# Transformer block: gated delta-rule attention, cross-attention, top-two mixture of experts

A Trainium2 kernel in Tile, and a series of changes to it. Each change is traced through the code, then its result is given.

The kernel keeps the activations of eight 128-token slabs, four batches each, in the SBUF tiles `xs` and passes them through a gated delta-rule attention, a cross-attention and an eight-expert feed-forward layer. In the first stage the generators `project`, `prepare`, `invert` and `scan` are resumed in turn by `interleave`, so that their instructions alternate in the code. TensorE writes every product to one of eight PSUM banks under the tag `bank`; ScalarE and VectorE drain the banks, and GpSimd does masks, scalings and powers in SBUF. Pools with a fixed slot count per tag hold the intermediates, and when all slots of its tag are held, a new tile waits at its first write until an earlier tile of its tag has had its last use. The recurrent `state` tiles, the `halo` tile and `xs` carry data from one step to the next, ordered by the dependencies on those tiles.

## The kernel

This version passes the check below.

~~~python
from contextlib import ExitStack
import numpy as np
import concourse.bass as bass
import concourse.tile as tile
from concourse import mybir
from concourse._compat import with_exitstack
F32 = mybir.dt.float32
I32 = mybir.dt.int32
AF = mybir.ActivationFunctionType
ALU = mybir.AluOpType
AX = mybir.AxisListType
PSUM = bass.MemoryType.PSUM
P = 128
B, T, D = 4, 1024, 256
NS = T // P
KC = D // P
H, HK, HV = 4, 64, 128
DV = H * HV
NCH = (2 * D + DV) // P
NQK = 2 * D // P
KCONV = 4
HALO = KCONV - 1
XH, XD, SC = 16, 64, 77
XC = XH * XD // P
NE, FF = 8, 512
FC = FF // P
EPS = 1e-5
LEVELS = (2, 4, 8, 16, 32, 64)
C_LNW, C_LNB = 0, KC
C_CONV = 2 * KC
C_XQ = C_CONV + NCH * KCONV
C_XK = C_XQ + 1
C_GB = C_XK + 1
C_UB = C_GB + NE * FC
NCOLS = C_UB + NE * FC
R_ALOG, R_DT, R_NW = 0, H, 2 * H
NROWS = 2 * H + HV
K_ID, K_LE, K_GT, K_NGE, K_ONE, K_M1, K_M1T = range(7)
K_LEV = 7
NSQ = K_LEV + len(LEVELS)
N_POS, N_PART, N_HEAD = 0, SC, SC + 1
N_LT = N_HEAD + 2
NNARROW = N_LT + NE * NE
def _consts():
    k = np.arange(P)[:, None]
    c = np.arange(P)[None, :]
    def level(m):
        return (k // m == c // m + 1) & ((c // m) % 2 == 0)
    sq = np.zeros((NSQ, P, P), np.float32)
    sq[K_ID] = k == c
    sq[K_LE] = k <= c
    sq[K_GT] = k > c
    sq[K_NGE] = -1.0 * (c >= k)
    sq[K_ONE] = 1.0
    sq[K_M1] = level(1)
    sq[K_M1T] = level(1).T
    for n, m in enumerate(LEVELS):
        sq[K_LEV + n] = level(m)
    narrow = np.zeros((P, NNARROW), np.float32)
    narrow[:, N_POS : N_POS + SC] = np.arange(SC)
    narrow[:, N_PART] = np.arange(P)
    narrow[:, N_HEAD : N_HEAD + 2] = k // XD == np.arange(2)
    e = np.arange(NE)
    narrow[:, N_LT:] = (e[None, :] < e[:, None]).reshape(-1)
    return np.ascontiguousarray(sq.transpose(1, 0, 2)), narrow
@with_exitstack
def kernel_body(ctx: ExitStack, tc: tile.TileContext, a: dict, out: bass.AP):
    nc = tc.nc
    mm = nc.tensor.matmul
    def bc(ap, shape):
        return ap.to_broadcast(shape)
    const = ctx.enter_context(tc.tile_pool(name="const", bufs=1))
    keep = ctx.enter_context(tc.tile_pool(name="keep", bufs=1))
    ps_pool = ctx.enter_context(tc.tile_pool(name="ps", bufs=8, space=PSUM))
    def bank(name):
        return ps_pool.tile([P, 512], F32, tag="bank", name=name)
    sq = const.tile([P, NSQ, P], F32, name="sq")
    nc.sync.dma_start(out=sq, in_=a["consts"])
    nw = const.tile([P, NNARROW], F32, name="nw")
    nc.sync.dma_start(out=nw, in_=a["narrow"])
    cols = const.tile([P, NCOLS], F32, name="cols")
    nc.sync.dma_start(out=cols, in_=a["cols"])
    rows = const.tile([P, NROWS], F32, name="rows")
    nc.sync.dma_start(out=rows, in_=a["rows"])
    ident, le, gt, nge, ones = (sq[:, n, :] for n in (K_ID, K_LE, K_GT, K_NGE, K_ONE))
    nhalf = const.tile([P, XH], F32, name="nhalf")
    nc.gpsimd.memset(nhalf, -0.5)
    xs = []
    for i in range(NS):
        xt = keep.tile([P, B, D], F32, tag=f"xs{i}", name=f"xs{i}")
        nc.sync.dma_start(out=xt, in_=a["x"][:, i * P : (i + 1) * P, :].rearrange("b p d -> p b d"))
        xs.append(xt)
    def rsqrt(pool, src, n, eps, scale, name):
        r = pool.tile([P, n], F32, tag=name, name=name, bufs=4)
        nc.vector.tensor_scalar(r, src, scale, eps, ALU.mult, ALU.add)
        nc.gpsimd.tensor_tensor(r, r, nhalf[:, :n], ALU.pow)
        return r
    def layernorm(pool, dst, src, name):
        st = pool.tile([P, 6], F32, tag=f"st{name}", name=f"st{name}", bufs=4)
        mv = pool.tile([P, 2], F32, tag=f"mv{name}", name=f"mv{name}", bufs=4)
        nc.vector.bn_stats(st, src)
        nc.vector.bn_aggr(mv, st)
        r = rsqrt(pool, mv[:, 1:2], 1, EPS, 1.0, f"rs{name}")
        nc.vector.tensor_scalar(dst, src, mv[:, 0:1], r, ALU.subtract, ALU.mult)
    def interleave(*gens):
        gens = list(gens)
        while gens:
            for g in list(gens):
                if next(g, gens) is gens:
                    gens.remove(g)
    scan_scope, proj_scope = ExitStack(), ExitStack()
    wp = scan_scope.enter_context(tc.tile_pool(name="dw", bufs=1))
    wk = scan_scope.enter_context(tc.tile_pool(name="dwk", bufs=2))
    slab = scan_scope.enter_context(tc.tile_pool(name="dslab", bufs=3))
    pj = proj_scope.enter_context(tc.tile_pool(name="pj", bufs=1, side="right"))
    wqkv = pj.tile([P, KC, NCH * P], F32, name="wqkv")
    wba = pj.tile([P, KC, 2 * H], F32, name="wba")
    off = 0
    for name, n in (("L0_attn_Wq", D), ("L0_attn_Wk", D), ("L0_attn_Wv", DV)):
        nc.scalar.dma_start(
            out=wqkv[:, :, off : off + n], in_=a[name].rearrange("(c p) n -> p c n", p=P)
        )
        off += n
    nc.scalar.dma_start(out=wba, in_=a["wba"].rearrange("(c p) n -> p c n", p=P))
    wg = wp.tile([P, KC, DV], F32, name="wg")
    nc.scalar.dma_start(out=wg, in_=a["L0_attn_Wg"].rearrange("(c p) n -> p c n", p=P))
    wo = wp.tile([P, H, D], F32, name="wo")
    nc.scalar.dma_start(out=wo, in_=a["L0_attn_Wo"].rearrange("(h p) n -> p h n", p=P))
    nega = pj.tile([P, H], F32, name="nega")
    nc.scalar.activation(nega, rows[:, R_ALOG : R_ALOG + H], AF.Exp)
    nc.vector.tensor_scalar(nega, nega, 1e30, -1.0, ALU.min, ALU.mult)
    state = []
    for b in range(B):
        s = wp.tile([P, 2, 2 * HV], F32, tag=f"state{b}", name=f"state{b}")
        nc.gpsimd.memset(s, 0.0)
        state.append(s)
    halo = pj.tile([P, NCH, B, HALO], F32, name="halo")
    nc.gpsimd.memset(halo, 0.0)
    def project(i, made):
        nT = slab.tile([P, KC, B * P], F32, tag="nT", name="nT")
        nrm = []
        for b in range(B):
            n = pj.tile([P, D], F32, tag="nrm", name="nrm", bufs=4)
            layernorm(slab, n, xs[i][:, b, :], "a")
            nrm.append(n)
        for c in range(KC):
            pt = bank("pt")
            for b in range(B):
                nc.tensor.transpose(
                    pt[:, b * P : (b + 1) * P], nrm[b][:, c * P : (c + 1) * P], ident
                )
            yield
            nc.vector.tensor_scalar(
                nT[:, c, :],
                pt,
                cols[:, C_LNW + c : C_LNW + c + 1],
                cols[:, C_LNB + c : C_LNB + c + 1],
                ALU.mult,
                ALU.add,
            )
        pb = bank("pb")
        pba = pb[:, 0 : B * 2 * H].rearrange("p (b n) -> p b n", b=B)
        for b in range(B):
            for kc in range(KC):
                mm(
                    pba[:, b, :],
                    lhsT=nT[:, kc, b * P : (b + 1) * P],
                    rhs=wba[:, kc, :],
                    start=kc == 0,
                    stop=kc == KC - 1,
                )
        yield
        def small(name):
            return slab.tile([P, B, H], F32, tag=name, name=name)
        beta, za, u, s, s2, p, g = (small(n) for n in ("beta", "za", "u", "s", "s2", "p", "g"))
        nc.scalar.activation(beta, pba[:, :, 0:H], AF.Exp, scale=-1.0)
        nc.vector.tensor_tensor(
            za,
            pba[:, :, H : 2 * H],
            bc(rows[:, R_DT : R_DT + H].unsqueeze(1), [P, B, H]),
            ALU.add,
        )
        nc.vector.tensor_scalar_add(beta, beta, 1.0)
        nc.vector.reciprocal(beta, beta)
        nc.vector.scalar_tensor_tensor(u, za, -1.0, za, ALU.mult, ALU.max)
        nc.scalar.activation(u, u, AF.Exp, scale=-1.0)
        nc.vector.tensor_scalar_add(s, u, 2.0)
        nc.vector.reciprocal(s, s)
        nc.vector.tensor_tensor(s, s, u, ALU.mult)
        nc.vector.tensor_tensor(s2, s, s, ALU.mult)
        nc.vector.tensor_scalar_mul(p, s2, 1.0 / 17)
        for k in (15, 13, 11, 9, 7, 5, 3):
            nc.vector.scalar_tensor_tensor(p, p, 1.0 / k, s2, ALU.add, ALU.mult)
        nc.vector.scalar_tensor_tensor(p, p, 1.0, s, ALU.add, ALU.mult)
        nc.vector.tensor_scalar_max(za, za, 0.0)
        nc.vector.scalar_tensor_tensor(g, p, 2.0, za, ALU.mult, ALU.add)
        nc.vector.tensor_tensor(g, g, bc(nega.unsqueeze(1), [P, B, H]), ALU.mult)
        nc.vector.tensor_scalar_max(g, g, -1e30)
        pd = bank("pd")
        for n, m in enumerate((le, gt, ones)):
            mm(
                pd[:, n * B * H : (n + 1) * B * H],
                lhsT=m,
                rhs=g.rearrange("p b h -> p (b h)"),
                start=True,
                stop=True,
            )
        yield
        ex = slab.tile([P, 3, B, H], F32, tag="ex", name="ex")
        nc.scalar.activation(ex.rearrange("p n b h -> p (n b h)"), pd[:, 0 : 3 * B * H], AF.Exp)
        nb, cw, cd = (small(n) for n in ("nb", "cw", "cd"))
        nc.vector.tensor_scalar_mul(nb, beta, -1.0)
        nc.vector.tensor_scalar_mul(cw, ex[:, 0], -1.0)
        nc.vector.tensor_tensor(cd, ex[:, 1], beta, ALU.mult)
        el = slab.tile([P, B, 2], F32, tag="el", name="el")
        whole = ex[:, 2].rearrange("p b (r q) -> p b r q", q=2)
        for par in range(2):
            h0 = par * HK
            nc.vector.tensor_copy(el[h0 : h0 + HK], whole[h0 : h0 + HK, :, :, par])
        chans = []
        for c in range(NCH):
            pp = bank("pp")
            for kc in range(KC):
                mm(
                    pp,
                    lhsT=wqkv[:, kc, c * P : (c + 1) * P],
                    rhs=nT[:, kc, :],
                    start=kc == 0,
                    stop=kc == KC - 1,
                )
            yield
            pre = pj.tile([P, B, HALO + P], F32, tag="pre", name="pre", bufs=2)
            nc.gpsimd.tensor_copy(pre[:, :, 0:HALO], halo[:, c])
            nc.scalar.copy(pre[:, :, HALO:], pp.rearrange("p (b t) -> p b t", b=B))
            nc.gpsimd.tensor_copy(halo[:, c], pre[:, :, P : P + HALO])
            ch = pj.tile([P, B, P], F32, tag=f"ch{c}", name="ch", bufs=2)
            w0 = C_CONV + c * KCONV
            nc.vector.tensor_scalar_mul(ch, pre[:, :, 0:P], cols[:, w0 : w0 + 1])
            for j in range(1, KCONV):
                nc.vector.scalar_tensor_tensor(
                    ch, pre[:, :, j : j + P], cols[:, w0 + j : w0 + j + 1], ch, ALU.mult, ALU.add
                )
            nc.scalar.activation(ch, ch, AF.Silu)
            chans.append(ch)
        made.update(nT=nT, chans=chans, g=g, ex=ex, nb=nb, cw=cw, cd=cd, el=el)
    def work(name, shape, **kw):
        return wk.tile(shape, F32, tag=name, name=name, **kw)
    def scale(dst, src, by, n):
        nc.gpsimd.tensor_tensor(dst, src, bc(by.unsqueeze(2), [P, H, n]), ALU.mult)
    def prepare(b, made, t):
        g, ex, chans = made["g"], made["ex"], made["chans"]
        pt = bank("ptok")
        for c in range(NQK):
            nc.tensor.transpose(pt[:, c * P : (c + 1) * P], chans[c][:, b, :], ident)
        ee = work("ee", [P, H, 2, P])
        nc.gpsimd.tensor_tensor(
            ee[:, :, 1, :], bc(le.unsqueeze(1), [P, H, P]), bc(g[:, b, :].unsqueeze(2), [P, H, P]), ALU.mult
        )
        yield
        pt3 = pt.rearrange("p (h d) -> p h d", d=HK)
        sqr = work("sqr", [P, 2 * H, HK], bufs=3)
        nc.scalar.activation(sqr, pt3, AF.Square)
        ss = slab.tile([P, 2 * H], F32, tag="ss", name="ss", bufs=4)
        nc.vector.tensor_reduce(ss, sqr, AX.X, ALU.add)
        rr = rsqrt(slab, ss, 2 * H, 1e-6, 1.0, "rr")
        nc.gpsimd.tensor_scalar_mul(rr[:, 0:H], rr[:, 0:H], HK**-0.5)
        pe = bank("pe")
        mm(pe, lhsT=gt, rhs=ee[:, :, 1, :], start=True, stop=True)
        nc.scalar.activation(ee[:, :, 0, :], pe.rearrange("p (h t) -> p h t", h=H), AF.Exp)
        scale(ee[:, :, 0, :], ee[:, :, 0, :], made["nb"][:, b, :], P)
        nc.gpsimd.tensor_tensor(
            ee[:, :, 1, :], ee[:, :, 0, :], bc(nge.unsqueeze(1), [P, H, P]), ALU.mult
        )
        yield
        qk = work("qk", [P, 2 * H, HK])
        nc.vector.tensor_tensor(qk, pt3, bc(rr.unsqueeze(2), [P, 2 * H, HK]), ALU.mult)
        t["kw"], t["kd"] = work("kw", [P, H, HK], bufs=4), work("kd", [P, H, HK], bufs=4)
        qd = work("qd", [P, H, HK], bufs=3)
        scale(qd, qk[:, :H], ex[:, 0, b, :], HK)
        scale(t["kw"], qk[:, H:], made["cw"][:, b, :], HK)
        scale(t["kd"], qk[:, H:], made["cd"][:, b, :], HK)
        pv = bank("pv")
        for c in range(H):
            nc.tensor.transpose(pv[:, c * P : (c + 1) * P], chans[NQK + c][:, b, :], ident)
        yield
        t["vt"] = work("vt", [P, H, HV], bufs=4)
        nc.scalar.copy(t["vt"].rearrange("p h v -> p (h v)"), pv)
        pq = bank("pq")
        for r in range(2):
            for n, h0 in enumerate((H, 0)):
                nc.tensor.transpose(
                    pq[:, (2 * r + n) * P : (2 * r + n + 1) * P],
                    qk[:, h0 + 2 * r : h0 + 2 * r + 2, :].rearrange("p h d -> p (h d)"),
                    ident,
                )
        yield
        kqT = work("kqT", [P, 2, 2, P])
        nc.scalar.copy(kqT.rearrange("p r n t -> p (r n t)"), pq)
        pqd = bank("pqd")
        for r in range(2):
            nc.tensor.transpose(
                pqd[:, r * P : (r + 1) * P],
                qd[:, 2 * r : 2 * r + 2, :].rearrange("p h d -> p (h d)"),
                ident,
            )
        yield
        t["qdT"] = work("qdT", [P, 2, P], bufs=4)
        nc.scalar.copy(t["qdT"].rearrange("p r t -> p (r t)"), pqd[:, 0 : 2 * P])
        t["bp"] = bp = work("bp", [P, H, 2, P], bufs=4)
        for par in range(2):
            h0 = par * HK
            pk = bank("pk")
            for r in range(2):
                mm(
                    pk[:, r * 2 * P : (r + 1) * 2 * P],
                    lhsT=kqT[h0 : h0 + HK, r, 0, :],
                    rhs=kqT[h0 : h0 + HK, r, :, :].rearrange("p n t -> p (n t)"),
                    start=True,
                    stop=True,
                )
            yield
            nc.vector.tensor_tensor(
                bp.rearrange("p (r q) n t -> p r q (n t)", q=2)[:, :, par, :],
                pk.rearrange("p (r x) -> p r x", r=2),
                ee.rearrange("p (r q) n t -> p r q (n t)", q=2)[:, :, par, :],
                ALU.mult,
            )
    def invert(t):
        bp = t["bp"]
        pw = bank("pw")
        for h in range(H):
            nc.tensor.transpose(pw[:, h * P : (h + 1) * P], bp[:, h, 0, :], ident)
        tr = work("tr", [P, H, P], bufs=4)
        t["tt"] = tt = work("tt", [P, H, P], bufs=4)
        ib = bc(ident.unsqueeze(1), [P, H, P])
        m1, m1t = (bc(sq[:, n, :].unsqueeze(1), [P, H, P]) for n in (K_M1, K_M1T))
        nc.gpsimd.tensor_tensor(tt, bp[:, :, 0, :], m1t, ALU.mult)
        nc.gpsimd.tensor_tensor(tt, tt, ib, ALU.add)
        yield
        nc.vector.tensor_tensor(tr, pw.rearrange("p (h t) -> p h t", h=H), m1, ALU.mult)
        nc.vector.tensor_tensor(tr, tr, ib, ALU.add)
        for n, m in enumerate(LEVELS):
            def half(x, k, m=m):
                return x.rearrange("p h (j k m) -> p h j k m", k=2, m=m)[:, :, :, k, :]
            pl = bank("pl")
            for h in range(H):
                mm(
                    pl[:, h * HK : (h + 1) * HK],
                    lhsT=bp[:, h, 0, :],
                    rhs=half(tr, 0)[:, h],
                    start=True,
                    stop=True,
                )
            p1 = work("p1", [P, H, P], bufs=4)
            nc.gpsimd.memset(half(p1, 1), 0.0)
            yield
            mask = half(sq[:, K_LEV + n : K_LEV + n + 1, :], 0)
            nc.vector.tensor_tensor(
                half(p1, 0),
                pl[:, 0 : H * HK].rearrange("p (h j m) -> p h j m", h=H, m=m),
                bc(mask, [P, H, HK // m, m]),
                ALU.mult,
            )
            pu = bank("pu")
            for h in range(H):
                if m < P // 2:
                    mm(
                        pu[:, h * HK : (h + 1) * HK],
                        lhsT=tt[:, h, :],
                        rhs=half(p1, 0)[:, h],
                        start=True,
                        stop=True,
                    )
                mm(
                    pu[:, (H + h) * HK : (H + h + 1) * HK],
                    lhsT=p1[:, h, :],
                    rhs=half(tt, 1)[:, h],
                    start=True,
                    stop=True,
                )
            yield
            for k, x in ((0, tr), (1, tt)):
                if k == 1 or m < P // 2:
                    nc.vector.tensor_tensor(
                        half(x, k),
                        half(x, k),
                        pu[:, k * H * HK : (k + 1) * H * HK].rearrange(
                            "p (h j m) -> p h j m", h=H, m=m
                        ),
                        ALU.add,
                    )
    def scan(i, b, made, t):
        tt, bp, nT = t["tt"], t["bp"], made["nT"]
        pwt = bank("pwt")
        for h in range(H):
            h0 = (h % 2) * HK
            mm(
                pwt[h0 : h0 + HK, (h // 2) * P : (h // 2 + 1) * P],
                lhsT=t["kw"][:, h, :],
                rhs=tt[:, h, :],
                start=True,
                stop=True,
            )
        yield
        wt = work("qd", [P, 2, P], bufs=3)
        nc.scalar.copy(wt.rearrange("p r t -> p (r t)"), pwt[:, 0 : 2 * P])
        py = bank("py")
        for h in range(H):
            mm(
                py[:, h * HV : (h + 1) * HV],
                lhsT=tt[:, h, :],
                rhs=t["vt"][:, h, :],
                start=h == 0,
                stop=False,
            )
        for r in range(2):
            mm(
                py[:, r * 2 * HV : (r + 1) * 2 * HV],
                lhsT=wt[:, r, :],
                rhs=state[b][:, r, :],
                start=False,
                stop=r == 1,
            )
        yield
        y = work("p1", [P, H, HV], bufs=4)
        nc.vector.tensor_copy(y.rearrange("p h v -> p (h v)"), py)
        po = bank("po")
        for r in range(2):
            mm(
                po[:, r * 2 * HV : (r + 1) * 2 * HV],
                lhsT=t["qdT"][:, r, :],
                rhs=state[b][:, r, :],
                start=r == 0,
                stop=False,
            )
        for h in range(H):
            mm(
                po[:, h * HV : (h + 1) * HV],
                lhsT=bp[:, h, 1, :],
                rhs=y[:, h, :],
                start=False,
                stop=h == H - 1,
            )
        pst = bank("pst")
        for h in range(H):
            h0 = (h % 2) * HK
            mm(
                pst[h0 : h0 + HK, (h // 2) * HV : (h // 2 + 1) * HV],
                lhsT=t["kd"][:, h, :],
                rhs=y[:, h, :],
                start=True,
                stop=True,
            )
        for h in range(H):
            r, q = h // 2, h % 2
            s = state[b][q * HK : (q + 1) * HK, r, q * HV : (q + 1) * HV]
            nc.vector.scalar_tensor_tensor(
                s,
                s,
                made["el"][q * HK : (q + 1) * HK, b, r : r + 1],
                pst[q * HK : (q + 1) * HK, r * HV : (r + 1) * HV],
                ALU.mult,
                ALU.add,
            )
        yield
        po3 = po.rearrange("p (h v) -> p h v", h=H)
        osq = work("sqr", [P, H, HV], bufs=3)
        nc.scalar.activation(osq, po3, AF.Square)
        so = slab.tile([P, H], F32, tag="so", name="so", bufs=4)
        nc.vector.tensor_reduce(so, osq, AX.X, ALU.add)
        ro = rsqrt(slab, so, H, EPS, 1.0 / HV, "ro")
        yield
        pg = bank("pg")
        for kc in range(KC):
            mm(
                pg,
                lhsT=nT[:, kc, b * P : (b + 1) * P],
                rhs=wg[:, kc, :],
                start=kc == 0,
                stop=kc == KC - 1,
            )
        sg = work("sqr", [P, H, HV], bufs=3)
        nc.scalar.activation(sg, pg.rearrange("p (h v) -> p h v", h=H), AF.Silu)
        nc.gpsimd.tensor_tensor(
            sg, sg, bc(rows[:, R_NW : R_NW + HV].unsqueeze(1), [P, H, HV]), ALU.mult
        )
        og = work("tr", [P, H, HV], bufs=4)
        nc.vector.tensor_tensor(og, po3, bc(ro.unsqueeze(2), [P, H, HV]), ALU.mult)
        nc.gpsimd.tensor_tensor(og, og, sg, ALU.mult)
        yield
        pot = bank("pot")
        for h in range(H):
            nc.tensor.transpose(pot[:, h * P : (h + 1) * P], og[:, h, :], ident)
        yield
        ot = work("tt", [P, H, P], bufs=4)
        nc.scalar.copy(ot.rearrange("p h t -> p (h t)"), pot)
        px = bank("px")
        for h in range(H):
            mm(px[:, 0:D], lhsT=ot[:, h, :], rhs=wo[:, h, :], start=h == 0, stop=h == H - 1)
        yield
        x1 = work("qd", [P, D], bufs=3)
        nc.vector.scalar_tensor_tensor(x1, xs[i][:, b, :], 2.0, px[:, 0:D], ALU.mult, ALU.add)
        layernorm(slab, xs[i][:, b, :], x1, "b")
    made = [{} for _ in range(NS)]
    parts = [[{} for _ in range(B)] for _ in range(NS)]
    def ready(i, b):
        while "chans" not in made[i]:
            yield
        yield from prepare(b, made[i], parts[i][b])
    def turn(i, b):
        if i >= 0:
            yield from scan(i, b, made[i], parts[i][b])
        if i + 1 < NS:
            yield from ready(i + 1, b)
    interleave(project(0, made[0]))
    interleave(*(ready(0, b) for b in (0, 1)))
    for i in range(NS):
        ahead = [project(i + 1, made[i + 1])] if i + 1 < NS else []
        interleave(*(invert(parts[i][b]) for b in (0, 1)), *(turn(i - 1, b) for b in (2, 3)), *ahead)
        if i + 1 == NS:
            break
        interleave(*(invert(parts[i][b]) for b in (2, 3)), *(turn(i, b) for b in (0, 1)))
    proj_scope.close()
    xw_scope, xkv_scope = ExitStack(), ExitStack()
    xw = xw_scope.enter_context(tc.tile_pool(name="xw", bufs=1, side="right"))
    xkv = xkv_scope.enter_context(tc.tile_pool(name="xkv", bufs=1, side="right"))
    xwq = xw.tile([P, KC, XH * XD], F32, name="xwq")
    xwo = xw.tile([P, XC, D], F32, name="xwo")
    xwk = xkv.tile([P, KC, XH * XD], F32, name="xwk")
    xwv = xkv.tile([P, KC, XH * XD], F32, name="xwv")
    for w, n in ((xwk, "Wk"), (xwv, "Wv"), (xwq, "Wq"), (xwo, "Wo")):
        nc.sync.dma_start(
            out=w, in_=a[f"L0_xattn_{n}"].rearrange("(c p) n -> p c n", p=P)
        )
    interleave(*(invert(parts[i][b]) for b in (2, 3)), *(turn(i, b) for b in (0, 1)))
    interleave(*(turn(i, b) for b in (2, 3)))
    scan_scope.close()
    ew = ctx.enter_context(tc.tile_pool(name="ew", bufs=2))
    def expert_weights(e):
        gw = ew.tile([P, KC, FF], F32, tag="gw", name="gw")
        uw = ew.tile([P, KC, FF], F32, tag="uw", name="uw")
        dw = ew.tile([P, FC, D], F32, tag="dw", name="dw")
        for w, n in ((gw, "gate_w"), (uw, "up_w"), (dw, "down_w")):
            nc.sync.dma_start(out=w, in_=a[f"L0_ffn_{n}"][e].rearrange("(c p) n -> p c n", p=P))
        return gw, uw, dw
    weights = {}
    x_scope = ExitStack()
    xk = x_scope.enter_context(tc.tile_pool(name="xk", bufs=1))
    xp = x_scope.enter_context(tc.tile_pool(name="xp", bufs=2))
    kbd = xk.tile([P, XC, B, 2 * SC], F32, name="kbd")
    nc.gpsimd.memset(kbd, 0.0)
    vs = xk.tile([SC, B, XH * XD], F32, name="vs")
    ctx_scope = ExitStack()
    cp = ctx_scope.enter_context(tc.tile_pool(name="cp", bufs=2))
    cx = cp.tile([SC, B, D], F32, name="cx", bufs=1)
    nc.sync.dma_start(out=cx, in_=a["ctx_1024"].rearrange("b s d -> s b d"))
    leni = cp.tile([P, B], I32, name="leni", bufs=1)
    nc.sync.dma_start(out=leni, in_=a["lens"])
    for e in range(2):
        weights[e] = expert_weights(e)
    lens = xk.tile([P, B], F32, name="lens")
    nc.vector.tensor_copy(lens, leni)
    alive = xk.tile([SC, B], F32, name="alive")
    nc.vector.tensor_scalar(alive, lens[:SC], nw[:SC, N_PART : N_PART + 1], None, ALU.is_gt)
    bias = xk.tile([P, B, SC], F32, name="bias")
    for b in range(B):
        nc.vector.tensor_scalar(
            bias[:, b, :], nw[:, N_POS : N_POS + SC], lens[:, b : b + 1], -1e9, ALU.is_ge, ALU.mult
        )
    wqk = xk.tile([P, 1], F32, name="wqk")
    nc.vector.tensor_tensor(wqk, cols[:, C_XQ : C_XQ + 1], cols[:, C_XK : C_XK + 1], ALU.mult)
    cT = cp.tile([P, KC, B * SC], F32, name="cT", bufs=1)
    for c in range(KC):
        pt = bank("pc")
        for b in range(B):
            nc.tensor.transpose(
                pt[:, b * SC : (b + 1) * SC], cx[:, b, c * P : (c + 1) * P], ident[:SC, :SC]
            )
        nc.vector.tensor_copy(cT[:, c, :], pt[:, 0 : B * SC])
    def context(b):
        def projected(w, j):
            ps = bank("pkv")
            for kc in range(KC):
                mm(
                    ps[:SC, :],
                    lhsT=cT[:, kc, b * SC : (b + 1) * SC],
                    rhs=w[:, kc, j * 512 : (j + 1) * 512],
                    start=kc == 0,
                    stop=kc == KC - 1,
                )
            return ps[:SC, :]
        for j in range(2):
            pv = projected(xwv, j)
            yield
            nc.scalar.copy(vs[:, b, j * 512 : (j + 1) * 512], pv)
        for j in range(2):
            pk = projected(xwk, j)
            yield
            pk3 = pk.rearrange("p (h d) -> p h d", d=XD)
            ksq = cp.tile([SC, XH // 2, XD], F32, tag="ksq", name="ksq")
            nc.scalar.activation(ksq, pk3, AF.Square)
            ks = cp.tile([SC, XH // 2], F32, tag="ks", name="ks")
            nc.vector.tensor_reduce(ks, ksq, AX.X, ALU.add)
            kr = cp.tile([SC, XH // 2], F32, tag="kr", name="kr")
            nc.vector.tensor_scalar(kr, ks, 1.0 / XD, EPS, ALU.mult, ALU.add)
            nc.gpsimd.tensor_tensor(kr, kr, nhalf[:SC, : XH // 2], ALU.pow)
            nc.gpsimd.tensor_scalar_mul(kr, kr, alive[:, b : b + 1])
            kn = cp.tile([SC, XH // 2, XD], F32, tag="kn", name="kn", bufs=4)
            nc.vector.tensor_tensor(kn, pk3, bc(kr.unsqueeze(2), [SC, XH // 2, XD]), ALU.mult)
            yield
            pt = bank("pkt")
            for c in range(4):
                nc.tensor.transpose(
                    pt[:, c * SC : (c + 1) * SC],
                    kn[:, 2 * c : 2 * c + 2, :].rearrange("p h d -> p (h d)"),
                    ident[:SC, :SC],
                )
            yield
            for q in range(2):
                r = slice(q * XD, (q + 1) * XD)
                nc.vector.tensor_scalar_mul(
                    kbd[r, 4 * j : 4 * j + 4, b, q * SC : (q + 1) * SC],
                    pt[r, 0 : 4 * SC].rearrange("p (c s) -> p c s", s=SC),
                    wqk[r],
                )
    interleave(*(context(b) for b in range(B)))
    ctx_scope.close()
    xkv_scope.close()
    xq = x_scope.enter_context(tc.tile_pool(name="xq", bufs=2))
    def queries(i, t):
        xT = xp.tile([P, KC, B * P], F32, tag="xT", name="xT", bufs=1)
        for c in range(KC):
            pt = bank("pxt")
            for b in range(B):
                nc.tensor.transpose(
                    pt[:, b * P : (b + 1) * P], xs[i][:, b, c * P : (c + 1) * P], ident
                )
            yield
            nc.scalar.copy(xT[:, c, :], pt)
        t["qT"] = qT = xq.tile([P, XC, B * P], F32, tag="qT", name="qT")
        pss = bank("pss")
        for c in range(XC):
            pp = bank("pq")
            for kc in range(KC):
                mm(
                    pp,
                    lhsT=xwq[:, kc, c * P : (c + 1) * P],
                    rhs=xT[:, kc, :],
                    start=kc == 0,
                    stop=kc == KC - 1,
                )
            yield
            nc.scalar.copy(qT[:, c, :], pp)
            qsq = xp.tile([P, B * P], F32, tag="qsq", name="qsq")
            nc.scalar.activation(qsq, pp, AF.Square)
            yield
            for b in range(B):
                mm(
                    pss[:, b * XH + 2 * c : b * XH + 2 * c + 2],
                    lhsT=qsq[:, b * P : (b + 1) * P],
                    rhs=nw[:, N_HEAD : N_HEAD + 2],
                    start=True,
                    stop=True,
                )
        ss = xp.tile([P, B, XH], F32, tag="qss", name="qss")
        nc.vector.tensor_copy(ss.rearrange("p b h -> p (b h)"), pss[:, 0 : B * XH])
        t["ss"] = ss
    def attend(i, b, t):
        rq = rsqrt(xp, t["ss"][:, b, :], XH, XD * EPS, 1.0, "rq")
        sc = xq.tile([P, XH, SC], F32, tag="sc", name="sc", bufs=4)
        for c0, n in ((0, 3), (3, 3), (6, 2)):
            ps = bank("psc")
            for c in range(c0, c0 + n):
                mm(
                    ps[:, (c - c0) * 2 * SC : (c - c0 + 1) * 2 * SC],
                    lhsT=t["qT"][:, c, b * P : (b + 1) * P],
                    rhs=kbd[:, c, b, :],
                    start=True,
                    stop=True,
                )
            yield
            nc.vector.tensor_tensor(
                sc[:, 2 * c0 : 2 * (c0 + n), :],
                ps[:, 0 : n * 2 * SC].rearrange("p (h s) -> p h s", s=SC),
                bc(rq[:, 2 * c0 : 2 * (c0 + n)].unsqueeze(2), [P, 2 * n, SC]),
                ALU.mult,
            )
        nc.gpsimd.tensor_tensor(sc, sc, bc(bias[:, b : b + 1, :], [P, XH, SC]), ALU.add)
        yield
        top = xp.tile([P, XH], F32, tag="top", name="top", bufs=4)
        nc.vector.tensor_reduce(top, sc, AX.X, ALU.max)
        nc.vector.tensor_tensor(sc, sc, bc(top.unsqueeze(2), [P, XH, SC]), ALU.subtract)
        nc.scalar.activation(sc, sc, AF.Exp)
        yield
        den = xp.tile([P, XH], F32, tag="den", name="den", bufs=4)
        nc.vector.tensor_reduce(den, sc, AX.X, ALU.add)
        nc.vector.reciprocal(den, den)
        nc.gpsimd.tensor_tensor(sc, sc, bc(den.unsqueeze(2), [P, XH, SC]), ALU.mult)
        yield
        oT = xp.tile([P, XC, P], F32, tag="oT", name="oT", bufs=4)
        for g in range(4):
            pt = bank("pat")
            for h in range(4):
                nc.tensor.transpose(pt[:SC, h * P : (h + 1) * P], sc[:, 4 * g + h, :], ident)
            yield
            aT = xp.tile([SC, 4, P], F32, tag="aT", name="aT", bufs=3)
            if g % 2:
                nc.scalar.copy(aT.rearrange("p h t -> p (h t)"), pt[:SC, :])
            else:
                nc.vector.tensor_copy(aT.rearrange("p h t -> p (h t)"), pt[:SC, :])
            po = bank("pav")
            for h in range(4):
                r = slice((h % 2) * XD, (h % 2 + 1) * XD)
                mm(
                    po[r, (h // 2) * P : (h // 2 + 1) * P],
                    lhsT=vs[:, b, (4 * g + h) * XD : (4 * g + h + 1) * XD],
                    rhs=aT[:, h, :],
                    start=True,
                    stop=True,
                )
            yield
            nc.scalar.copy(oT[:, 2 * g : 2 * g + 2, :].rearrange("p c t -> p (c t)"), po[:, 0 : 2 * P])
        px = bank("pxo")
        for c in range(XC):
            mm(px[:, 0:D], lhsT=oT[:, c, :], rhs=xwo[:, c, :], start=c == 0, stop=c == XC - 1)
        yield
        x2 = xp.tile([P, D], F32, tag="x2", name="x2")
        nc.vector.tensor_tensor(x2, xs[i][:, b, :], px[:, 0:D], ALU.add)
        layernorm(xp, xs[i][:, b, :], x2, "c")
    t = [{} for _ in range(NS)]
    interleave(queries(0, t[0]))
    for i in range(NS):
        ahead = [queries(i + 1, t[i + 1])] if i + 1 < NS else []
        interleave(*ahead, *(attend(i, b, t[i]) for b in range(B)))
    x_scope.close()
    xw_scope.close()
    ek = ctx.enter_context(tc.tile_pool(name="ek", bufs=1))
    ep = ctx.enter_context(tc.tile_pool(name="ep", bufs=2))
    rw = ek.tile([P, KC, NE], F32, name="rw")
    nc.scalar.dma_start(out=rw, in_=a["rwT"].rearrange("(c p) e -> p c e", p=P))
    db = ek.tile([NE, D], F32, name="db")
    nc.scalar.dma_start(out=db, in_=a["L0_ffn_down_b"])
    xTs, pws = [], []
    def route(i):
        xT = ek.tile([P, KC, B * P], F32, tag=f"xT{i}", name="xT3")
        for c in range(KC):
            pt = bank("pet")
            for b in range(B):
                nc.tensor.transpose(
                    pt[:, b * P : (b + 1) * P], xs[i][:, b, c * P : (c + 1) * P], ident
                )
            nc.scalar.copy(xT[:, c, :], pt)
        xTs.append(xT)
        pr = bank("pr")
        lg = pr[:, 0 : B * NE].rearrange("p (b e) -> p b e", b=B)
        for b in range(B):
            for c in range(KC):
                mm(
                    lg[:, b, :],
                    lhsT=xT[:, c, b * P : (b + 1) * P],
                    rhs=rw[:, c, :],
                    start=c == 0,
                    stop=c == KC - 1,
                )
        pw = ek.tile([P, B, NE], F32, tag=f"pw{i}", name="pw")
        red = ep.tile([P, B], F32, tag="red", name="red")
        def over(x):
            return bc(x.unsqueeze(2), [P, B, NE])
        nc.vector.tensor_reduce(red, lg, AX.X, ALU.max)
        nc.vector.tensor_tensor(pw, lg, over(red), ALU.subtract)
        nc.scalar.activation(pw, pw, AF.Exp)
        nc.vector.tensor_reduce(red, pw, AX.X, ALU.add)
        nc.vector.reciprocal(red, red)
        nc.vector.tensor_tensor(pw, pw, over(red), ALU.mult)
        big, same = (ep.tile([P, B, NE, NE], F32, tag=n, name=n) for n in ("big", "same"))
        pj_, pe_ = bc(pw.unsqueeze(2), [P, B, NE, NE]), bc(pw.unsqueeze(3), [P, B, NE, NE])
        lt = nw[:, N_LT : N_LT + NE * NE].rearrange("p (o e j) -> p o e j", o=1, e=NE)
        nc.vector.tensor_tensor(big, pj_, pe_, ALU.is_gt)
        nc.vector.tensor_tensor(same, pj_, pe_, ALU.is_equal)
        nc.vector.tensor_tensor(same, same, bc(lt, [P, B, NE, NE]), ALU.mult)
        nc.vector.tensor_tensor(big, big, same, ALU.add)
        rank = ep.tile([P, B, NE], F32, tag="rank", name="rank")
        nc.vector.tensor_reduce(rank, big, AX.X, ALU.add)
        nc.vector.scalar_tensor_tensor(pw, rank, 1.5, pw, ALU.is_lt, ALU.mult)
        nc.vector.tensor_reduce(red, pw, AX.X, ALU.add)
        nc.vector.tensor_scalar_add(red, red, 1e-9)
        nc.vector.reciprocal(red, red)
        nc.vector.tensor_tensor(pw, pw, over(red), ALU.mult)
        pws.append(pw)
    def output_bias(i):
        pt = bank("ppt")
        for b in range(B):
            mm(
                pt[:NE, b * P : (b + 1) * P],
                lhsT=pws[i][:, b, :],
                rhs=ident,
                start=True,
                stop=True,
            )
        pT = ep.tile([NE, B * P], F32, tag="pT", name="pT")
        nc.scalar.copy(pT, pt[:NE, :])
        for r in range(B // 2):
            px = bank("pdb")
            for j in range(2):
                b = 2 * r + j
                mm(
                    px[:, j * D : (j + 1) * D],
                    lhsT=pT[:, b * P : (b + 1) * P],
                    rhs=db,
                    start=True,
                    stop=True,
                )
            x = xs[i][:, 2 * r : 2 * r + 2, :]
            nc.vector.tensor_tensor(x, x, px.rearrange("p (b d) -> p b d", b=2), ALU.add)
    def hidden(e, i):
        gw, uw, _ = weights[e]
        hT = ep.tile([P, FC, B * P], F32, tag="hT", name="hT")
        for f in range(FC):
            pg, pu = bank("pgt"), bank("pup")
            for ps, w in ((pg, gw), (pu, uw)):
                for c in range(KC):
                    mm(
                        ps,
                        lhsT=w[:, c, f * P : (f + 1) * P],
                        rhs=xTs[i][:, c, :],
                        start=c == 0,
                        stop=c == KC - 1,
                    )
            k = e * FC + f
            sg = ep.tile([P, B * P], F32, tag="sg", name="sge", bufs=3)
            nc.scalar.activation(sg, pg, AF.Silu, bias=cols[:, C_GB + k : C_GB + k + 1])
            nc.vector.scalar_tensor_tensor(
                hT[:, f, :], pu, cols[:, C_UB + k : C_UB + k + 1], sg, ALU.add, ALU.mult
            )
        return hT
    def down(e, i, hT):
        dw = weights[e][2]
        for b in range(B):
            px = bank("pdn")
            for f in range(FC):
                mm(
                    px[:, 0:D],
                    lhsT=hT[:, f, b * P : (b + 1) * P],
                    rhs=dw[:, f, :],
                    start=f == 0,
                    stop=f == FC - 1,
                )
            x = xs[i][:, b, :]
            nc.vector.scalar_tensor_tensor(
                x, px[:, 0:D], pws[i][:, b, e : e + 1], x, ALU.mult, ALU.add
            )
        if e == NE - 1:
            y = ep.tile([P, B, D], F32, tag="y", name="yo")
            for b in range(B):
                layernorm(ep, y[:, b, :], xs[i][:, b, :], "d")
            nc.sync.dma_start(
                out=out[:, i * P : (i + 1) * P, :].rearrange("b p d -> p b d"), in_=y
            )
    last = None
    for e in range(NE):
        if e >= 2:
            weights[e] = expert_weights(e)
        for i in range(NS):
            if e == 0:
                route(i)
            hT = hidden(e, i)
            if e == 0:
                output_bias(i)
            if last:
                down(*last)
            last = (e, i, hT)
    down(*last)
_WHOLE = [
    "x",
    "ctx_1024",
    "L0_attn_Wq",
    "L0_attn_Wk",
    "L0_attn_Wv",
    "L0_attn_Wg",
    "L0_attn_Wo",
    "L0_xattn_Wq",
    "L0_xattn_Wk",
    "L0_xattn_Wv",
    "L0_xattn_Wo",
    "L0_ffn_gate_w",
    "L0_ffn_up_w",
    "L0_ffn_down_w",
    "L0_ffn_down_b",
]
def _laid_out(inputs):
    g = {k: np.asarray(v) for k, v in inputs.items()}
    def columns(v, n):
        return np.asarray(v).reshape(n, P).T
    conv = np.concatenate([g[f"L0_attn_conv_{n}"] for n in "qkv"], axis=0)
    cols = np.concatenate(
        [
            columns(g["L0_attn_ln_w"], KC),
            columns(g["L0_attn_ln_b"], KC),
            conv.reshape(NCH, P, KCONV).transpose(1, 0, 2).reshape(P, NCH * KCONV),
            np.tile(g["L0_xattn_q_norm_w"], P // XD).reshape(P, 1),
            np.tile(g["L0_xattn_k_norm_w"], P // XD).reshape(P, 1),
            columns(g["L0_ffn_gate_b"], NE * FC),
            columns(g["L0_ffn_up_b"], NE * FC),
        ],
        axis=1,
    )
    row = np.concatenate([g["L0_attn_A_log"], g["L0_attn_dt_bias"], g["L0_attn_norm_w"]])
    arrays = {k: g[k] for k in _WHOLE}
    arrays["cols"] = cols
    arrays["rows"] = np.tile(row[None, :], (P, 1))
    arrays["lens"] = np.tile(g["_lenS2"][None, :], (P, 1))
    arrays["wba"] = np.concatenate([g["L0_attn_Wb"], g["L0_attn_Wa"]], axis=1)
    arrays["rwT"] = g["L0_ffn_router_w"].T
    arrays["consts"], arrays["narrow"] = _consts()
    return {f"in_{k}": np.ascontiguousarray(v) for k, v in arrays.items()}
def kernel(**inputs):
    import concourse.bacc as _bacc
    from concourse.bass_utils import run_bass_kernel_spmd as _run
    nc = _bacc.Bacc("TRN2", target_bir_lowering=False, num_devices=1)
    arrays = _laid_out(inputs)
    args = {
        k[3:]: nc.dram_tensor(k, v.shape, mybir.dt.from_np(v.dtype), kind="ExternalInput").ap()
        for k, v in arrays.items()
    }
    out = nc.dram_tensor("out_0", (B, T, D), F32, kind="ExternalOutput").ap()
    with tile.TileContext(nc) as tc:
        kernel_body(tc, args, out)
    r = _run(nc, [arrays], core_ids=[0])
    return r.results[0]["out_0"]
~~~

## The check

Each version is built for the chip and then run in the instruction-level simulator with its race detector on. The run must end, and the outputs must be finite and agree with the reference within bounds. A version can fail by a data race (a PSUM bank conflict among them), a semaphore race, a deadlock, NaN or inf, wrong values, a read of memory that it has not written, or a refusal by the build. The simulator fills memory that was never written with NaN and refuses most reads of bytes that still belong to an earlier tile. Tile gives a tile its slot at its first write; tiles of one tag take their slots in the order in which the code first writes them, while other ready work may be reordered; a deadlock over slots is found when the kernel is built.

## Change 1, to the kernel above

~~~diff
--- before.py
+++ after.py
@@ -64,7 +64,7 @@
     narrow[:, N_LT:] = (e[None, :] < e[:, None]).reshape(-1)
     return np.ascontiguousarray(sq.transpose(1, 0, 2)), narrow
 @with_exitstack
-def kernel_body(ctx: ExitStack, tc: tile.TileContext, a: dict, out: bass.AP):
+def kernel_body(ctx: ExitStack, tc: tile.TileContext, a: dict, out: bass.AP, upto=3):
     nc = tc.nc
     mm = nc.tensor.matmul
     def bc(ap, shape):
@@ -95,13 +95,21 @@
         nc.vector.tensor_scalar(r, src, scale, eps, ALU.mult, ALU.add)
         nc.gpsimd.tensor_tensor(r, r, nhalf[:, :n], ALU.pow)
         return r
-    def layernorm(pool, dst, src, name):
+    def moments(pool, src, name):
         st = pool.tile([P, 6], F32, tag=f"st{name}", name=f"st{name}", bufs=4)
         mv = pool.tile([P, 2], F32, tag=f"mv{name}", name=f"mv{name}", bufs=4)
         nc.vector.bn_stats(st, src)
         nc.vector.bn_aggr(mv, st)
+        return mv
+    def layernorm(pool, dst, src, name):
+        mv = moments(pool, src, name)
         r = rsqrt(pool, mv[:, 1:2], 1, EPS, 1.0, f"rs{name}")
         nc.vector.tensor_scalar(dst, src, mv[:, 0:1], r, ALU.subtract, ALU.mult)
+    def dump():
+        for i in range(NS):
+            nc.sync.dma_start(
+                out=out[:, i * P : (i + 1) * P, :].rearrange("b p d -> p b d"), in_=xs[i]
+            )
     def interleave(*gens):
         gens = list(gens)
         while gens:
@@ -402,7 +410,7 @@
                 stop=True,
             )
         yield
-        wt = work("qd", [P, 2, P], bufs=3)
+        wt = work("wt", [P, 2, P])
         nc.scalar.copy(wt.rearrange("p r t -> p (r t)"), pwt[:, 0 : 2 * P])
         py = bank("py")
         for h in range(H):
@@ -535,6 +543,9 @@
     interleave(*(invert(parts[i][b]) for b in (2, 3)), *(turn(i, b) for b in (0, 1)))
     interleave(*(turn(i, b) for b in (2, 3)))
     scan_scope.close()
+    if upto == 1:
+        xkv_scope.close(), xw_scope.close()
+        return dump()
     ew = ctx.enter_context(tc.tile_pool(name="ew", bufs=2))
     def expert_weights(e):
         gw = ew.tile([P, KC, FF], F32, tag="gw", name="gw")
@@ -734,6 +745,8 @@
         interleave(*ahead, *(attend(i, b, t[i]) for b in range(B)))
     x_scope.close()
     xw_scope.close()
+    if upto == 2:
+        return dump()
     ek = ctx.enter_context(tc.tile_pool(name="ek", bufs=1))
     ep = ctx.enter_context(tc.tile_pool(name="ep", bufs=2))
     rw = ek.tile([P, KC, NE], F32, name="rw")
~~~

The change gives `wt` in `scan` its own two-slot tag, splits `moments` out of `layernorm`, and adds an `upto` argument with early returns through `dump`. Two things are to be checked: whether two slots of `wt` serve the interleaved `scan` generators without a wait that cannot end, and whether the `dwk` pool with its added tag fits in SBUF beside `pj` and later `xw` and `xkv`.

`wt` is first written by `nc.scalar.copy(wt.rearrange("p r t -> p (r t)"), pwt[:, 0 : 2 * P])` and last read by the two matmuls with `lhsT=wt[:, r, :]` into `py`. Both stand between the same two yields of `scan`, so one generator's reads precede the next generator's copy in the code. No `interleave` holds more than two scanning `turn` generators. The matmuls need `tt`, `vt`, `state[b]` and a `py` bank, all supplied by earlier code, and never a later `wt`. Each slot therefore comes free.

Per partition, `dwk` holds 85 KiB of earlier tags plus two 1 KiB slots of `wt`, which makes 87. With `const` 8.06, `keep` 32, `dw` 16 and `dslab` 15.78 this is 158.84 KiB, and `pj` adds 48.59 for 207.44. The Trainium skill's page "SBUF — State Buffer" gives about 208 KiB usable, so the pools fit.

After `proj_scope.close()`, `xw` and `xkv` need 16 KiB each, less than `pj` held. `kernel` passes no `upto`, so the default 3 enters neither early return.

Verdict: it passes the check.

Result: the version passed the check.

## Change 2, to the kernel above

~~~diff
--- before.py
+++ after.py
@@ -479,7 +479,7 @@
                 start=kc == 0,
                 stop=kc == KC - 1,
             )
-        sg = work("sqr", [P, H, HV], bufs=3)
+        sg = work("sg", [P, H, HV])
         nc.scalar.activation(sg, pg.rearrange("p (h v) -> p h v", h=H), AF.Silu)
         nc.gpsimd.tensor_tensor(
             sg, sg, bc(rows[:, R_NW : R_NW + HV].unsqueeze(1), [P, H, HV]), ALU.mult
@@ -498,7 +498,7 @@
         for h in range(H):
             mm(px[:, 0:D], lhsT=ot[:, h, :], rhs=wo[:, h, :], start=h == 0, stop=h == H - 1)
         yield
-        x1 = work("qd", [P, D], bufs=3)
+        x1 = work("x1", [P, D])
         nc.vector.scalar_tensor_tensor(x1, xs[i][:, b, :], 2.0, px[:, 0:D], ALU.mult, ALU.add)
         layernorm(slab, xs[i][:, b, :], x1, "b")
     made = [{} for _ in range(NS)]
~~~

The change moves `sg` from tag `sqr` and `x1` from tag `qd` to tags of their own, each with the default count of the pool. Two things are to be checked: whether the `dwk` pool with both added tags fits in SBUF beside `pj` and later `xw` and `xkv`, and whether two slots each of `sg` and `x1` serve the interleaved `scan` generators.

`sg` is `[P, H, HV]` in float32, 2 KiB per partition, and `x1` is 1 KiB. With two slots each, the new tags add 4 and 2 KiB. Nothing is given back: `sqr` and `osq` keep three slots of `sqr`, and `qd` and `wt` keep three of `qd`. So `dwk` grows from 85 to 91 KiB.

When `pj` is placed, `const` holds 8.06 KiB, `keep` 32, `dw` 16, `dwk` 91 and `dslab` 15.78, together 162.84. The Trainium skill's page "SBUF — State Buffer" leaves about 208 KiB per partition after the DMA-descriptor scratch, so about 45 remain. `pj` needs 8 for `wqkv`, 32 for eight `ch` tags of two slots, 4 for `nrm`, 4.1 for `pre` and 0.47 for its small tiles, which is 48.59 KiB. It does not fit. The later `xw` and `xkv` would need only 32.

Both `sg` and `x1` are written and read out within one resumption of `scan`, so two slots would serve the pair of generators. The space refusal stops the build regardless.

Verdict: the build refuses it.

Result: the version was refused by the build.

~~~text
ValueError: Not enough space for pool "pj" with 48.59375 kb per partition, max_allocated=0 in MemoryType.SB. There was 45 kb per partition left
  Pool allocated at kernel.py:115
  line 927, in kernel: kernel_body(tc, args, out)
~~~

## Change 3, on top of change 1

~~~diff
--- before.py
+++ after.py
@@ -119,7 +119,7 @@
     scan_scope, proj_scope = ExitStack(), ExitStack()
     wp = scan_scope.enter_context(tc.tile_pool(name="dw", bufs=1))
     wk = scan_scope.enter_context(tc.tile_pool(name="dwk", bufs=2))
-    slab = scan_scope.enter_context(tc.tile_pool(name="dslab", bufs=3))
+    slab = scan_scope.enter_context(tc.tile_pool(name="dslab", bufs=2))
     pj = proj_scope.enter_context(tc.tile_pool(name="pj", bufs=1, side="right"))
     wqkv = pj.tile([P, KC, NCH * P], F32, name="wqkv")
     wba = pj.tile([P, KC, 2 * H], F32, name="wba")
@@ -241,14 +241,15 @@
             nc.gpsimd.tensor_copy(pre[:, :, 0:HALO], halo[:, c])
             nc.scalar.copy(pre[:, :, HALO:], pp.rearrange("p (b t) -> p b t", b=B))
             nc.gpsimd.tensor_copy(halo[:, c], pre[:, :, P : P + HALO])
-            ch = pj.tile([P, B, P], F32, tag=f"ch{c}", name="ch", bufs=2)
+            acc = pj.tile([P, B, P], F32, tag="acc", name="acc", bufs=2)
             w0 = C_CONV + c * KCONV
-            nc.vector.tensor_scalar_mul(ch, pre[:, :, 0:P], cols[:, w0 : w0 + 1])
+            nc.vector.tensor_scalar_mul(acc, pre[:, :, 0:P], cols[:, w0 : w0 + 1])
             for j in range(1, KCONV):
                 nc.vector.scalar_tensor_tensor(
-                    ch, pre[:, :, j : j + P], cols[:, w0 + j : w0 + j + 1], ch, ALU.mult, ALU.add
-                )
-            nc.scalar.activation(ch, ch, AF.Silu)
+                    acc, pre[:, :, j : j + P], cols[:, w0 + j : w0 + j + 1], acc, ALU.mult, ALU.add
+                )
+            ch = pj.tile([P, B, P], F32, tag=f"ch{c}", name="ch", bufs=2)
+            nc.scalar.activation(ch, acc, AF.Silu)
             chans.append(ch)
         made.update(nT=nT, chans=chans, g=g, ex=ex, nb=nb, cw=cw, cd=cd, el=el)
     def work(name, shape, **kw):
@@ -283,7 +284,7 @@
         qk = work("qk", [P, 2 * H, HK])
         nc.vector.tensor_tensor(qk, pt3, bc(rr.unsqueeze(2), [P, 2 * H, HK]), ALU.mult)
         t["kw"], t["kd"] = work("kw", [P, H, HK], bufs=4), work("kd", [P, H, HK], bufs=4)
-        qd = work("qd", [P, H, HK], bufs=3)
+        qd = work("qd", [P, H, HK])
         scale(qd, qk[:, :H], ex[:, 0, b, :], HK)
         scale(t["kw"], qk[:, H:], made["cw"][:, b, :], HK)
         scale(t["kd"], qk[:, H:], made["cd"][:, b, :], HK)
@@ -506,7 +507,7 @@
         for h in range(H):
             mm(px[:, 0:D], lhsT=ot[:, h, :], rhs=wo[:, h, :], start=h == 0, stop=h == H - 1)
         yield
-        x1 = work("qd", [P, D], bufs=3)
+        x1 = work("x1", [P, D])
         nc.vector.scalar_tensor_tensor(x1, xs[i][:, b, :], 2.0, px[:, 0:D], ALU.mult, ALU.add)
         layernorm(slab, xs[i][:, b, :], x1, "b")
     made = [{} for _ in range(NS)]
@@ -544,7 +545,7 @@
     interleave(*(turn(i, b) for b in (2, 3)))
     scan_scope.close()
     if upto == 1:
-        xkv_scope.close(), xw_scope.close()
+        xw_scope.close(), xkv_scope.close()
         return dump()
     ew = ctx.enter_context(tc.tile_pool(name="ew", bufs=2))
     def expert_weights(e):
~~~

The change cuts `slab` to two slots, accumulates the convolution in a new `acc` tile, gives `x1` its own tag, leaves `qd` two slots, and swaps two closes under `upto == 1`. Two things are to be checked: whether `project` can write its `nT` without waiting on `scan` reads whose banks come later, and whether two slots of `qd` serve the interleaved `prepare` generators.

`nT` has two slots in `slab`, so `nT` of slab 2 needs the slot of slab 0, while slab 1 holds the other. The last readers of slab 0's `nT` are the `pg` matmuls of `scan` for batches 2 and 3. At `i` equal to 1 these run beside `project(2, made[2])` in one `interleave`. `project` writes `nT[:, 0, :]` in its second resumption and starts `pb` in its third; `scan` starts `pg` in its fifth. All banks share the tag `bank`, whose tiles are first written in code order, so `pg` comes after `pb`.

The circle closes. `nT` of slab 2 waits for slab 0's slot; that slot waits for the `pg` matmuls; `pg` waits for `pb` to be started; the first matmul into `pb` reads `nT` of slab 2. Free banks do not help, since order holds `pg` back. Behind it, channels 0 and 1 keep both `pre` slots, waiting for `pp`.

`qd` is requested only by `prepare`, written in its third resumption and last read by the `pqd` transposes in its fifth. With two such generators, two slots suffice. The build deadlocks on `nT`.

Verdict: it deadlocks.

Result: the version deadlocked.

~~~text
DeadlockException: Deadlock detected!
Tile pre_1949 (needed by I-1950, InstTensorCopy from kernel.py::241) is waiting for a slot of tag 'pre' (without tag= or offset=, a tile's tag is its name) of pool 'pj' (bufs=2); all of that tag's slots are held by pre_1835, pre_1883.
Tile nT_1539 (needed by I-1617, InstTensorScalarPtr from kernel.py::161) is waiting for a slot of tag 'nT' (without tag= or offset=, a tile's tag is its name) of pool 'dslab' (bufs=2); all of that tag's slots are held by nT_125, nT_484.
Tile nrm_3938 (needed by I-3946, InstTensorScalarPtr from kernel.py::107) is waiting for a slot of tag 'nrm' (without tag= or offset=, a tile's tag is its name) of pool 'pj' (bufs=4); all of that tag's slots are held by nrm_2739, nrm_2748, nrm_2757, nrm_2766.
[cut]
~~~

## Change 4, to the kernel above

~~~diff
--- before.py
+++ after.py
@@ -229,18 +229,19 @@
                     stop=kc == KC - 1,
                 )
             yield
-            pre = pj.tile([P, B, HALO + P], F32, tag="pre", name="pre", bufs=2)
+            pre = pj.tile([P, B, HALO + P], F32, tag="pre", name="pre", bufs=3)
             nc.gpsimd.tensor_copy(pre[:, :, 0:HALO], halo[:, c])
             nc.scalar.copy(pre[:, :, HALO:], pp.rearrange("p (b t) -> p b t", b=B))
             nc.gpsimd.tensor_copy(halo[:, c], pre[:, :, P : P + HALO])
-            ch = pj.tile([P, B, P], F32, tag=f"ch{c}", name="ch", bufs=2)
+            acc = pj.tile([P, B, P], F32, tag="acc", name="acc", bufs=2)
             w0 = C_CONV + c * KCONV
-            nc.vector.tensor_scalar_mul(ch, pre[:, :, 0:P], cols[:, w0 : w0 + 1])
+            nc.vector.tensor_scalar_mul(acc, pre[:, :, 0:P], cols[:, w0 : w0 + 1])
             for j in range(1, KCONV):
                 nc.vector.scalar_tensor_tensor(
-                    ch, pre[:, :, j : j + P], cols[:, w0 + j : w0 + j + 1], ch, ALU.mult, ALU.add
-                )
-            nc.scalar.activation(ch, ch, AF.Silu)
+                    acc, pre[:, :, j : j + P], cols[:, w0 + j : w0 + j + 1], acc, ALU.mult, ALU.add
+                )
+            ch = pj.tile([P, B, P], F32, tag=f"ch{c}", name="ch")
+            nc.scalar.activation(ch, acc, AF.Silu)
             chans.append(ch)
         made.update(nT=nT, chans=chans, g=g, ex=ex, nb=nb, cw=cw, cd=cd, el=el)
     def work(name, shape, **kw):
~~~

The change accumulates the convolution in a two-slot `acc`, writes only the Silu result to `ch`, gives `ch` one slot per channel and `pre` three. Two things are to be checked: whether each `ch` slot is freed by `prepare` of the previous slab without needing later work of `project`, and whether `pre` and `acc` drain the `pp` banks far enough for that `prepare` to get its banks.

Within slab `i`, `project(i + 1, made[i + 1])` writes channel `c` of `ch` in resumption 6 + c. The `turn` generators of batches 2 and 3 enter `prepare` in resumption 8, where `ptok` reads channels 0 to 3; `pv` reads 4 to 7 in resumption 10. `turn` is resumed before `project`, so channels 2 to 7 are written after those reads in the code. Only the Silu writes of channels 0 and 1 stand earlier, and they wait for `ptok`. Those transposes need the old `chans`, `ident` and a bank, never a new `ch`. Batches 0 and 1 were read in the preceding `interleave`; for slab 0, `scan` is skipped and `prepare` starts at once.

Before `ptok`, `pp` of channels 0 and 1 is copied into `pre` and summed into the two `acc` slots, which then wait. `acc` of channel 2 comes after `ptok` in the code, and `pp` of channel 2 has the third `pre` slot. With both `ptok` banks, live banks are two `pl`, two `ptok` and one `pp`, five of eight. `ptok` runs, frees both `ch` slots, and the channels continue. `pj` shrinks to 38.66 KiB.

Verdict: it passes the check.

Result: the version passed the check.

## Change 5, on top of change 1

~~~diff
--- before.py
+++ after.py
@@ -83,7 +83,7 @@
     rows = const.tile([P, NROWS], F32, name="rows")
     nc.sync.dma_start(out=rows, in_=a["rows"])
     ident, le, gt, nge, ones = (sq[:, n, :] for n in (K_ID, K_LE, K_GT, K_NGE, K_ONE))
-    nhalf = const.tile([P, XH], F32, name="nhalf")
+    nhalf = const.tile([P, 64], F32, name="nhalf")
     nc.gpsimd.memset(nhalf, -0.5)
     xs = []
     for i in range(NS):
@@ -119,7 +119,7 @@
     scan_scope, proj_scope = ExitStack(), ExitStack()
     wp = scan_scope.enter_context(tc.tile_pool(name="dw", bufs=1))
     wk = scan_scope.enter_context(tc.tile_pool(name="dwk", bufs=2))
-    slab = scan_scope.enter_context(tc.tile_pool(name="dslab", bufs=3))
+    slab = scan_scope.enter_context(tc.tile_pool(name="dslab", bufs=2))
     pj = proj_scope.enter_context(tc.tile_pool(name="pj", bufs=1, side="right"))
     wqkv = pj.tile([P, KC, NCH * P], F32, name="wqkv")
     wba = pj.tile([P, KC, 2 * H], F32, name="wba")
@@ -260,20 +260,21 @@
         pt = bank("ptok")
         for c in range(NQK):
             nc.tensor.transpose(pt[:, c * P : (c + 1) * P], chans[c][:, b, :], ident)
-        ee = work("ee", [P, H, 2, P])
+        gm = work("gm", [P, H, P], bufs=1)
         nc.gpsimd.tensor_tensor(
-            ee[:, :, 1, :], bc(le.unsqueeze(1), [P, H, P]), bc(g[:, b, :].unsqueeze(2), [P, H, P]), ALU.mult
+            gm, bc(le.unsqueeze(1), [P, H, P]), bc(g[:, b, :].unsqueeze(2), [P, H, P]), ALU.mult
         )
         yield
         pt3 = pt.rearrange("p (h d) -> p h d", d=HK)
-        sqr = work("sqr", [P, 2 * H, HK], bufs=3)
+        sqr = work("sqr", [P, 2 * H, HK])
         nc.scalar.activation(sqr, pt3, AF.Square)
         ss = slab.tile([P, 2 * H], F32, tag="ss", name="ss", bufs=4)
         nc.vector.tensor_reduce(ss, sqr, AX.X, ALU.add)
         rr = rsqrt(slab, ss, 2 * H, 1e-6, 1.0, "rr")
         nc.gpsimd.tensor_scalar_mul(rr[:, 0:H], rr[:, 0:H], HK**-0.5)
         pe = bank("pe")
-        mm(pe, lhsT=gt, rhs=ee[:, :, 1, :], start=True, stop=True)
+        mm(pe, lhsT=gt, rhs=gm.rearrange("p h t -> p (h t)"), start=True, stop=True)
+        ee = work("ee", [P, H, 2, P])
         nc.scalar.activation(ee[:, :, 0, :], pe.rearrange("p (h t) -> p h t", h=H), AF.Exp)
         scale(ee[:, :, 0, :], ee[:, :, 0, :], made["nb"][:, b, :], P)
         nc.gpsimd.tensor_tensor(
@@ -283,7 +284,7 @@
         qk = work("qk", [P, 2 * H, HK])
         nc.vector.tensor_tensor(qk, pt3, bc(rr.unsqueeze(2), [P, 2 * H, HK]), ALU.mult)
         t["kw"], t["kd"] = work("kw", [P, H, HK], bufs=4), work("kd", [P, H, HK], bufs=4)
-        qd = work("qd", [P, H, HK], bufs=3)
+        qd = work("qd", [P, H, HK])
         scale(qd, qk[:, :H], ex[:, 0, b, :], HK)
         scale(t["kw"], qk[:, H:], made["cw"][:, b, :], HK)
         scale(t["kd"], qk[:, H:], made["cd"][:, b, :], HK)
@@ -472,7 +473,7 @@
             )
         yield
         po3 = po.rearrange("p (h v) -> p h v", h=H)
-        osq = work("sqr", [P, H, HV], bufs=3)
+        osq = work("sqr", [P, H, HV])
         nc.scalar.activation(osq, po3, AF.Square)
         so = slab.tile([P, H], F32, tag="so", name="so", bufs=4)
         nc.vector.tensor_reduce(so, osq, AX.X, ALU.add)
@@ -487,7 +488,7 @@
                 start=kc == 0,
                 stop=kc == KC - 1,
             )
-        sg = work("sqr", [P, H, HV], bufs=3)
+        sg = work("sg", [P, H, HV])
         nc.scalar.activation(sg, pg.rearrange("p (h v) -> p h v", h=H), AF.Silu)
         nc.gpsimd.tensor_tensor(
             sg, sg, bc(rows[:, R_NW : R_NW + HV].unsqueeze(1), [P, H, HV]), ALU.mult
@@ -506,45 +507,34 @@
         for h in range(H):
             mm(px[:, 0:D], lhsT=ot[:, h, :], rhs=wo[:, h, :], start=h == 0, stop=h == H - 1)
         yield
-        x1 = work("qd", [P, D], bufs=3)
+        x1 = work("x1", [P, D])
         nc.vector.scalar_tensor_tensor(x1, xs[i][:, b, :], 2.0, px[:, 0:D], ALU.mult, ALU.add)
         layernorm(slab, xs[i][:, b, :], x1, "b")
     made = [{} for _ in range(NS)]
-    parts = [[{} for _ in range(B)] for _ in range(NS)]
-    def ready(i, b):
-        while "chans" not in made[i]:
-            yield
-        yield from prepare(b, made[i], parts[i][b])
-    def turn(i, b):
-        if i >= 0:
-            yield from scan(i, b, made[i], parts[i][b])
-        if i + 1 < NS:
-            yield from ready(i + 1, b)
     interleave(project(0, made[0]))
-    interleave(*(ready(0, b) for b in (0, 1)))
     for i in range(NS):
+        t = [{} for _ in range(B)]
+        for b in range(0, B, 2):
+            interleave(prepare(b, made[i], t[b]), prepare(b + 1, made[i], t[b + 1]))
         ahead = [project(i + 1, made[i + 1])] if i + 1 < NS else []
-        interleave(*(invert(parts[i][b]) for b in (0, 1)), *(turn(i - 1, b) for b in (2, 3)), *ahead)
-        if i + 1 == NS:
-            break
-        interleave(*(invert(parts[i][b]) for b in (2, 3)), *(turn(i, b) for b in (0, 1)))
-    proj_scope.close()
-    xw_scope, xkv_scope = ExitStack(), ExitStack()
-    xw = xw_scope.enter_context(tc.tile_pool(name="xw", bufs=1, side="right"))
-    xkv = xkv_scope.enter_context(tc.tile_pool(name="xkv", bufs=1, side="right"))
-    xwq = xw.tile([P, KC, XH * XD], F32, name="xwq")
-    xwo = xw.tile([P, XC, D], F32, name="xwo")
-    xwk = xkv.tile([P, KC, XH * XD], F32, name="xwk")
-    xwv = xkv.tile([P, KC, XH * XD], F32, name="xwv")
-    for w, n in ((xwk, "Wk"), (xwv, "Wv"), (xwq, "Wq"), (xwo, "Wo")):
-        nc.sync.dma_start(
-            out=w, in_=a[f"L0_xattn_{n}"].rearrange("(c p) n -> p c n", p=P)
-        )
-    interleave(*(invert(parts[i][b]) for b in (2, 3)), *(turn(i, b) for b in (0, 1)))
-    interleave(*(turn(i, b) for b in (2, 3)))
+        interleave(*ahead, *(invert(t[b]) for b in range(B)))
+        interleave(*(scan(i, b, made[i], t[b]) for b in range(B)))
+        if i + 2 == NS:
+            proj_scope.close()
+            xw_scope, xkv_scope = ExitStack(), ExitStack()
+            xw = xw_scope.enter_context(tc.tile_pool(name="xw", bufs=1, side="right"))
+            xkv = xkv_scope.enter_context(tc.tile_pool(name="xkv", bufs=1, side="right"))
+            xwq = xw.tile([P, KC, XH * XD], F32, name="xwq")
+            xwo = xw.tile([P, XC, D], F32, name="xwo")
+            xwk = xkv.tile([P, KC, XH * XD], F32, name="xwk")
+            xwv = xkv.tile([P, KC, XH * XD], F32, name="xwv")
+            for w, n in ((xwk, "Wk"), (xwv, "Wv"), (xwq, "Wq"), (xwo, "Wo")):
+                nc.sync.dma_start(
+                    out=w, in_=a[f"L0_xattn_{n}"].rearrange("(c p) n -> p c n", p=P)
+                )
     scan_scope.close()
     if upto == 1:
-        xkv_scope.close(), xw_scope.close()
+        xw_scope.close(), xkv_scope.close()
         return dump()
     ew = ctx.enter_context(tc.tile_pool(name="ew", bufs=2))
     def expert_weights(e):
~~~

The change runs `prepare`, `invert` and `scan` slab by slab for all four batches, adds a one-slot `gm`, retags several tiles, cuts `slab` to two slots and moves `proj_scope.close()`. Two things are to be checked: whether the last slab's `chans` stay intact until `prepare` reads them, and whether four interleaved `scan` generators can proceed with two-slot tags and eight banks.

`const` 8.25, `keep` 32, `dw` 16, `dwk` 92, `dslab` 10.94 and `pj` 48.59 KiB make 207.78, within the 208 that the Trainium skill's page "SBUF — State Buffer" gives. `xw` and `xkv`, 32 KiB, must thus reuse the bytes of `pj`. `proj_scope.close()` stands before slab 7's `prepare`, but a tile's release depends on all its accessors, and scheduling follows the tracing of the whole body. Any DMA write of `xwk` and its fellows onto bytes of `ch` therefore waits for the `ptok` and `pv` transposes, which read nothing from `xw`. No `project` rewrites slab 7's `ch`, so `chans` stay intact.

In `scan`, `wt`, `osq`, `sg` and `x1` are each written and read out within one resumption, so two slots serve four generators. `y`, `ro`, `og` and `ot` have four. Each generator carries at most one bank across a yield; with `pst` or `pg` inside a resumption, at most five of eight are live in code order. `project` of slab i + 1 reuses the `slab` slots of slab i - 1, whose `scan` stands wholly earlier in the code, and the four `invert` generators have four slots each of `tr`, `tt` and `p1`.

In `prepare`, the second generator's `gm` waits for the first's `pe` matmul. That needs `gt`, its own `gm` and a bank behind two `ptok`, so the single slot comes free.

Verdict: it passes the check.

Result: the version passed the check.

## Change 6, on top of change 5

~~~diff
--- before.py
+++ after.py
@@ -237,18 +237,19 @@
                     stop=kc == KC - 1,
                 )
             yield
-            pre = pj.tile([P, B, HALO + P], F32, tag="pre", name="pre", bufs=2)
+            pre = pj.tile([P, B, HALO + P], F32, tag="pre", name="pre", bufs=3)
             nc.gpsimd.tensor_copy(pre[:, :, 0:HALO], halo[:, c])
             nc.scalar.copy(pre[:, :, HALO:], pp.rearrange("p (b t) -> p b t", b=B))
             nc.gpsimd.tensor_copy(halo[:, c], pre[:, :, P : P + HALO])
-            ch = pj.tile([P, B, P], F32, tag=f"ch{c}", name="ch", bufs=2)
+            acc = pj.tile([P, B, P], F32, tag="acc", name="acc", bufs=2)
             w0 = C_CONV + c * KCONV
-            nc.vector.tensor_scalar_mul(ch, pre[:, :, 0:P], cols[:, w0 : w0 + 1])
+            nc.vector.tensor_scalar_mul(acc, pre[:, :, 0:P], cols[:, w0 : w0 + 1])
             for j in range(1, KCONV):
                 nc.vector.scalar_tensor_tensor(
-                    ch, pre[:, :, j : j + P], cols[:, w0 + j : w0 + j + 1], ch, ALU.mult, ALU.add
-                )
-            nc.scalar.activation(ch, ch, AF.Silu)
+                    acc, pre[:, :, j : j + P], cols[:, w0 + j : w0 + j + 1], acc, ALU.mult, ALU.add
+                )
+            ch = pj.tile([P, B, P], F32, tag=f"ch{c}", name="ch")
+            nc.scalar.activation(ch, acc, AF.Silu)
             chans.append(ch)
         made.update(nT=nT, chans=chans, g=g, ex=ex, nb=nb, cw=cw, cd=cd, el=el)
     def work(name, shape, **kw):
~~~

The change accumulates the convolution in a two-slot `acc`, writes only the Silu result to `ch`, gives `ch` one slot per channel and `pre` three. Two things are to be checked: whether every `prepare` read of a slab's `ch` can finish before `project` of the next slab must write that slot, and whether `pre` and `acc` slots are freed in channel order so the `pp` banks drain.

For slab `i` the loop runs `prepare` for batches 0 and 1, then 2 and 3, to their ends before the `interleave` that resumes `project(i + 1, made[i + 1])`. In each `prepare`, `ptok` reads channels 0 to 3 and `pv` reads 4 to 7, so every `ch` has four reads, all earlier in the code than the next Silu into that slot. `invert` and `scan` use `t` and never `chans`. The transposes need `ident`, the old `ch` and banks that come ahead of those of `project`, so one slot per channel is free when needed. Slab 7 has no following `project`.

In one resumption, channel `c` copies `pp` into `pre`, saves the halo, forms `acc` in four operations and writes `ch` by `nc.scalar.activation(ch, acc, AF.Silu)`. The last read of `acc` is that Silu, and the last reads of `pre` are the halo copy and the fourth operation. `acc` of channel c + 2 and `pre` of channel c + 3 therefore wait only on earlier code. Each `pp` is drained by one `nc.scalar.copy` that stands ahead of the next `pp` in the code. `pj` falls from 48.59 to 38.66 KiB.

Verdict: it passes the check.

Result: the version passed the check.
